# A change to a kernel

A Trainium2 kernel in raw Bass. Each change is traced through the code before it is run; then its result is given, and at the end why.

## The inputs

From the reference program:

~~~python
kernel_name = 'mk_seq_postln_d2_jaxref_r4_8dbd4f'
~~~

The reference program's inputs, by name, type and shape:

~~~text
L0_attn_u: float32 [1, 4096, 256]
L0_attn_W_in: float32 [1160, 256]
L0_attn_conv_w: float32 [640, 1, 4]
L0_attn_conv_b: float32 [640]
L0_attn_dt_bias: float32 [8]
L0_attn_A_log: float32 [8]
L0_attn_D: float32 [8]
L0_attn_norm_w: float32 [512]
L0_attn_W_out: float32 [256, 512]
L0_ffn_cn_w1: float32 [256, 256]
L0_ffn_cn_b1: float32 [256]
L0_ffn_cn_w2: float32 [256, 128]
L0_ffn_cn_b2: float32 [128]
L0_ffn_cn_w3: float32 [128, 64]
L0_ffn_cn_b3: float32 [64]
L0_ffn_cn_w4: float32 [64, 1]
L0_ffn_cn_b4: float32 [1]
L0_ffn_gc_w1: float32 [256, 128]
L0_ffn_gc_b1: float32 [128]
L0_ffn_gc_w2: float32 [128, 64]
L0_ffn_gc_b2: float32 [64]
L0_ffn_gc_w3: float32 [64, 1]
L0_ffn_gc_b3: float32 [1]
L0_ffn_adaptive_range: float32 [1]
L1_attn_w_in: float32 [512, 256]
L1_attn_b_in: float32 [512]
L1_attn_w_dt: float32 [256, 256]
L1_attn_b_dt: float32 [256]
L1_attn_A_log: float32 [256, 16]
L1_attn_w_B: float32 [16, 256]
L1_attn_b_B: float32 [16]
L1_attn_w_C: float32 [16, 256]
L1_attn_b_C: float32 [16]
L1_attn_D: float32 [256]
L1_attn_w_out: float32 [256, 256]
L1_attn_b_out: float32 [256]
L1_attn_gamma: float32 [256]
L1_attn_beta: float32 [256]
L1_ffn_ln_gamma: float32 [256]
L1_ffn_ln_beta: float32 [256]
L1_ffn_fc1_q: int32 [256, 1024]
L1_ffn_fc1_scales: float32 [2, 1024]
L1_ffn_fc1_bias: float32 [1024]
L1_ffn_fc2_q: int32 [1024, 256]
L1_ffn_fc2_scales: float32 [8, 256]
L1_ffn_fc2_bias: float32 [256]
~~~

## The kernel

This version passes the check below. Parts that the changes do not touch are left out, as marked.

~~~python
import concourse.bass as bass
from concourse import mybir
from contextlib import ExitStack
F32 = mybir.dt.float32
F32R = mybir.dt.float32r
BF16 = mybir.dt.bfloat16
I32 = mybir.dt.int32
ALU = mybir.AluOpType
ACT = mybir.ActivationFunctionType
P = 128
T, DM = 4096, 256
TB = 512
NB = T // TB
CH = 128
NC = TB // CH
KD = DM // P
DI, DS, NH, HD, TAPS = 512, 64, 8, 64, 4
NX = (DI + 2 * DS) // P
DIN = 2 * DI + 2 * DS + P
NS = 16
FF = 1024
KF = FF // P
EPS = 1e-5
COLUMNS = [("cn_b1", KD), ("cn_b2", 1), ("cn_b3", 1), ("cn_w4", 1), ("gc_b1", 1), ("gc_b2", 1), ("gc_w3", 1),
# ... lines 25 to 27 left out
EVERYWHERE = [("cn_b4", 1), ("gc_b3", 1), ("adaptive_range", 1), ("c_gamma", DM), ("c_beta", DM)]
DMAS = 16
def passes(e, out, pairs):
    for n, (w, x) in enumerate(pairs):
        i = e.matmul(out, w, x, start=(n == 0), stop=(n == len(pairs) - 1))
    return i
def build(nc, d, out, scratch):
    with ExitStack() as ctx:
        def new_sem(name):
            return ctx.enter_context(nc.semaphore(name))
        step = new_sem("apart")
        def sb(name, shape, dt=F32, within=ctx):
            return within.enter_context(nc.sbuf_tensor(name, shape, dt))
        ident, ones = (sb(n, [P, P]) for n in ("ident", "ones"))
        mhalf, sign = sb("mhalf", [P, NC]), sb("sign", [P, 1])
        px = ctx.enter_context(ExitStack())
        x1T = px.enter_context(nc.sbuf_tensor("x1T", [P, KD, T], F32, side="right"))
        nets = sb("nets", [P, KD, TB])
# ... lines 46 to 48 left out
        columns, everywhere = sb("columns", [P, sum(n for _, n in COLUMNS)]), sb("everywhere", [P, sum(n for _, n in EVERYWHERE)])
        vec_at = {}
# ... lines 51 to 55 left out
        cn_b1, cn_b2, cn_b3, cn_b4 = (vec_at[n] for n in ("cn_b1", "cn_b2", "cn_b3", "cn_b4"))
        gc_b1, gc_b2, gc_b3, rng = (vec_at[n] for n in ("gc_b1", "gc_b2", "gc_b3", "adaptive_range"))
        cw4 = sb("cw4", [P, P])
        gw3 = sb("gw3", [64, P])
        hb4, hg3 = sb("hb4", [P, 1]), sb("hg3", [P, 1])
        def rows(v):
            return v.rearrange("(k p) n -> p k n", p=P)
        parts = sb("parts", [P, KD, NB])
        def after(e, s, count):
            if count > 0:
                e.wait_ge(s, count)
# ... lines 67 to 70 left out
        def first_layer():
# ... lines 72 to 78 left out
            def sem(name):
                return new_sem("s_" + name)
# ... lines 81 to 84 left out
            MD = DI // P
            W_h, W_l = a("W_h", [P, KD, DIN], F32R), a("W_l", [P, KD, DIN], F32R)
            W_out = a("W_out", [P, MD, DM])
            cw, cb, nw = vec_at["conv_w"].rearrange("p (m j) -> p m j", m=NX), vec_at["conv_b"], vec_at["norm_w"]
            dt_bias, Dcol, negA = vec_at["dt_bias"], vec_at["a_D"], a("negA", [P, 1])
            zeros = a("zeros", [P, CH])
            uT, u = a("uT", [P, KD, TB]), a("u", [P, NC, DM])
            uh, ul = two("uh", [P, KD, TB], F32R), two("ul", [P, KD, TB], F32R)
            raw, xf, C2, zs = a("raw", [P, NX, TB + TAPS - 1]), two("xf", [P, NX, TB]), two("C2", [P, TB]), two("zs", [P, MD, TB])
            va, vl, vd, dt, da = (a(n, [P, TB]) for n in ("r_va", "r_vl", "r_vd", "r_dt", "r_da"))
            E_ = vd
            dtT = two("dtT", [P, NC, NH])
            abc, Ebc = two("abc", [P, NH, CH]), two("Ebc", [P, MD, CH])
            L, M = a("L", [P, NH, CH]), a("M", [P, NH, CH])
            xs, xd, Bt, CE = two("xs", [P, DI]), a("xd", [P, DI]), two("Bt", [P, DS]), two("CE", [P, MD, CH])
            S, Sd, Sb = a("S", [P, MD, HD]), a("Sd", [P, MD, HD]), a("Sb", [P, MD, P])
            sq, sq2, sq1 = a("sq", [P, MD, CH]), a("sq2", [P, 2, CH]), a("sq1", [P, CH])
            ssn, rms = two("ssn", [P, 1]), two("rms", [P, 1])
            r = two("r", [P, NC, DM])
# ... lines 104 to 185 stand in the diff
                    e.dma_start(u[:, :, :], d["u"].rearrange("(n p) f -> p n f", p=P)[:, b * NC:(b + 1) * NC, :]).then_inc(ld_u, DMAS)
                def copy_C(b):
                    e.wait_ge(a_silu, 5 * b + 1)
                    after(e, p_CE, 4 * (b - 1))
# ... lines 190 to 192 left out
                def store_rows(b):
                    e.wait_ge(v_E, 5 * b + 5)
                    for tile, to, done in ((da, scratch["decays"], st_a), (E_, scratch["ramps"], st_E)):
                        e.dma_start(to[b * NC:(b + 1) * NC, :, :].rearrange("c h t -> h c t"),
                                    tile[0:NH, :].rearrange("h (c t) -> h c t", c=NC)).then_inc(done, DMAS)
                def load_rows(g):
# ... lines 199 to 201 left out
                    after(e, v_L, 2 * (g - 1))
                    e.dma_start(abc[g % 2][:, :, :], scratch["decays"][g:g + 1, :, :].to_broadcast([P, NH, CH])).then_inc(ld_a[g % 2], DMAS)
                    after(e, p_CE, g - 1)
                    after(e, p_Sd, g - 1)
# ... lines 206 to 217 stand in the diff
                            load_rows(NC * it + j + 2)
                        if j == 0 and live(it + 2):
                            load_uT(it + 2)
                        if j == 1:
                            load_u(it)
                        if j == 1 and live(it + 1):
                            copy_C(it + 1)
                        if j == 2 and live(it + 1):
# ... lines 226 to 246 stand in the diff
                    e.wait_ge(a_silu, 5 * b + 1)
                    e.wait_ge(ld_C2, 2 * DMAS * (b + 1))
# ... lines 249 to 255 stand in the diff
                    e.matmul(b_bc[:, P:2 * P], xf[b % 2][0:DS, NX - 1, ts], C2[b % 2][0:DS, ts], start=True, stop=True).then_inc(pe_pre, 1)
                    e.wait_ge(a_silu, 5 * b + 5)
                    after(e, v_xs, g)
                    for m in range(MD):
                        i = e.transpose(b_xt[:, m * P:(m + 1) * P], xf[b % 2][:, m, ts], ident[:, :])
                    i.then_inc(pe_pre, 1)
# ... lines 262 to 267 stand in the diff
                        i = e.matmul(b_y[:, m * CH:(m + 1) * CH], Sb[:, m, :], CE[g % 2][:, m, :], start=False, stop=False, skip_group_check=True)
                    i.then_inc(pe_off, 1)
                def within(b, j):
                    g = NC * b + j
                    e.wait_ge(v_M, g + 1)
                    e.wait_ge(v_xs, g + 1)
                    for h in range(NH):
                        m, half = h // 2, (h % 2) * HD
                        i = e.matmul(b_y[half:half + HD, m * CH:(m + 1) * CH], xs[g % 2][:, h * HD:(h + 1) * HD], M[:, h, :],
                                     start=False, stop=True, skip_group_check=True)
                    i.then_inc(pe_y, 1)
                def summary(b, j):
                    g = NC * b + j
# ... lines 281 to 286 stand in the diff
                    i.then_inc(pe_new, 1)
# ... lines 288 to 293 stand in the diff
                        i = e.matmul(b_op[:, 0:DM], zs[b % 2][:, m, ts], W_out[:, m, :], start=(m == 0), stop=(m == MD - 1))
                    i.then_inc(pe_op, 1)
                def turn_out(g):
                    e.wait_ge(a_n, g + 1)
                    after(e, v_S, min(NC * (g // NC + 2), NB * NC))
                    if g < NC * (NB - 1):
                        after(e, a_tx, g)
# ... lines 301 to 308 stand in the diff
                for it in range(NB + 1):
                    for j in range(NC):
                        if live(it):
                            carried(it, j)
# ... lines 313 to 320 left out
                        if 0 < NC * it + j <= NB * NC:
# ... lines 322 to 339 left out
            def scalar(e):
                def split_u(b):
                    e.wait_ge(ld_uT, DMAS * (b + 1))
                    after(e, pe_p, 10 * (b - 1))
# ... lines 344 to 370 stand in the diff
                    e.wait_ge(a_raw, 11 * b + 2 * i + 2)
                    e.activation(from_[:, :], from_[:, :], ACT.Identity, bias=cb[:, m:m + 1], scale=cw[:, m, TAPS - 1:TAPS]).then_inc(a_raw, 1)
                def silu_conv(b, i):
                    e.wait_ge(v_conv, 15 * b + 3 * i + 3)
                    e.activation(xf[b % 2][:, CONV[i], :], xf[b % 2][:, CONV[i], :], ACT.Silu).then_inc(a_silu, 1)
# ... lines 376 to 382 stand in the diff
                    after(e, pe_new, g - 1)
                    if j == 0:
                        e.activation(dtT[b % 2][:, :, :].rearrange("p c h -> p (c h)"), b_bc[:, 256:256 + NC * NH], ACT.Copy).then_inc(a_dtT, 1)
                    e.activation(Bt[g % 2][:, :], b_bc[:, 0:DS], ACT.Copy).then_inc(a_Bt, 1)
                def spread_S(g):
                    e.wait_ge(v_S, g + 1)
                    e.wait_ge(pe_off, g + 1)
                    e.activation(Sb[0:HD, :, 0:HD], S[0:HD, :, :], ACT.Copy)
                    e.activation(Sb[HD:P, :, HD:P], S[HD:P, :, :], ACT.Copy).then_inc(a_S, 1)
                def direct(b, j):
                    g = NC * b + j
                    after(e, v_g, g)
                    if j == 0:
                        e.wait_ge(a_silu, 5 * b + 5)
                    for m in range(MD):
                        i = e.activation(b_y[:, m * CH:(m + 1) * CH], xf[b % 2][:, m, j * CH:(j + 1) * CH], ACT.Copy, scale=Dcol[:, m:m + 1])
                    i.then_inc(a_Dx, 1)
                def square(b, j):
                    g = NC * b + j
                    e.wait_ge(v_g, g + 1)
                    after(e, p_sq, 2 * g - 1)
                    e.activation(sq[:, :, :], zs[b % 2][:, :, j * CH:(j + 1) * CH], ACT.Square).then_inc(a_sq, 1)
                def normalize(b):
                    e.wait_ge(p_ln, 4 * b + 4)
                    for c in range(NC):
                        e.activation(r[b % 2][:, c, :], r[b % 2][:, c, :], ACT.Identity, bias=nb[:, c:c + 1], scale=rs[:, c:c + 1]).then_inc(a_n, 1)
# ... lines 409 to 431 stand in the diff
                        if j == 0 and live(nxt):
                            row_parts(nxt)
                            halo(nxt)
                            evac_conv(nxt, 0)
                            row_logs(nxt)
                        if j == 1 and live(nxt):
                            row_decay(nxt)
                            silu_conv(nxt, 0)
                            evac_conv(nxt, 2)
                        if j == 2 and live(nxt + 1):
                            split_u(nxt + 1)
                        if j == 2 and live(nxt):
                            evac_conv(nxt, 4)
                            silu_conv(nxt, 2)
                        if j == 3 and live(nxt):
                            silu_conv(nxt, 4)
# ... lines 448 to 469 left out
                        if j == 3 and live(nxt):
                            silu_z(nxt, 1)
# ... lines 472 to 477 left out
                        if j == 3 and live(nxt):
                            silu_z(nxt, 2)
                        if j == 3 and it > 0:
                            evac_out(NC * (it - 1) + 3)
                        if j == 3 and live(nxt):
# ... lines 483 to 489 stand in the diff
                    for n, t in enumerate(range(TAPS - 2, -1, -1)):
                        after(e, v_conv, 15 * b + 3 * i + n if n else 0)
# ... lines 492 to 502 stand in the diff
                    e.wait_ge(v_E, 5 * b + 4)
                    e.memset(da[:, :].rearrange("p (c t) -> p c t", c=NC)[:, :, 0:1], 0.0).then_inc(v_E, 1)
                def inputs(b, j):
                    g = NC * b + j
                    e.wait_ge(pe_pre, 2 * g + 2)
                    e.wait_ge(a_dtT, b + 1)
                    after(e, pe_y, g - 1)
                    after(e, p_xd, g - 1)
                    e.tensor_tensor(heads(xs[g % 2][:, :]), heads(b_xt[:, :]), by_head(dtT[b % 2][:, j, :], HD), ALU.mult).then_inc(v_xs, 1)
                def decays(g):
                    e.wait_ge(ld_a[g % 2], DMAS * (g // 2 + 1))
                    after(e, p_xd, g)
                    after(e, v_M, g)
                    for half in (0, 1):
                        hs = slice(half * NH // 2, (half + 1) * NH // 2)
                        e.tensor_tensor_scan(L[:, hs, :].rearrange("p h t -> p (h t)"), abc[g % 2][:, hs, :].rearrange("p h t -> p (h t)"), b_id[:, :],
                                             zeros[:, 0:1], ALU.mult, ALU.add).then_inc(v_L, 1)
                def mask(g):
# ... lines 521 to 523 left out
                    e.wait_ge(a_Bt, g + 1)
                    e.tensor_tensor(M[:, :, :], L[:, :, :], b_bc[:, P:2 * P].rearrange("p (o t) -> p o t", o=1).to_broadcast([P, NH, CH]), ALU.mult).then_inc(v_M, 1)
                def state(g):
                    e.wait_ge(pe_new, g + 1)
                    e.wait_ge(p_Sd, g + 1)
                    after(e, a_S, g)
                    e.tensor_tensor(S[:, :, :].rearrange("p m f -> p (m f)"), Sd[:, :, :].rearrange("p m f -> p (m f)"), b_new[:, 0:MD * HD], ALU.add).then_inc(v_S, 1)
                def gate(b, j):
                    g = NC * b + j
                    part = zs[b % 2][:, :, j * CH:(j + 1) * CH]
                    e.wait_ge(pe_y, g + 1)
                    e.wait_ge(a_z, 4 * b + 4)
                    e.tensor_tensor(part, b_y[:, :].rearrange("p (m t) -> p m t", m=MD), part, ALU.mult).then_inc(v_g, 1)
                def mean_square(g):
                    e.wait_ge(pe_op, g + 1)
                    after(e, p_rms, g - 1)
                    e.tensor_scalar(ssn[g % 2][:, :], b_op[:, DM:DM + 1], 1.0 / DI, EPS, ALU.mult, ALU.add).then_inc(v_ssn, 1)
                def residual(g):
                    b, j = g // NC, g % NC
                    e.wait_ge(p_rms, g + 1)
                    e.wait_ge(ld_u, DMAS * (b + 1))
                    after(e, pe_tx, g - 7)
                    e.scalar_tensor_tensor(r[b % 2][:, j, :], b_op[:, 0:DM], rms[g % 2][:, 0:1], u[:, j, :], ALU.mult, ALU.add).then_inc(v_r, 1)
                    e.wait_ge(v_r, g + 1)
                    e.bn_stats(st[:, j, :], r[b % 2][:, j, :]).then_inc(v_st, 1)
                    e.wait_ge(v_st, 2 * g + 1)
                    e.sem_inc(step, 1)
                    e.bn_aggr(mv[:, j, :], st[:, j, :]).then_inc(v_st, 1)
# ... lines 552 to 563 stand in the diff
                    for j in range(NC):
                        g = NC * it + j
                        if live(it):
                            inputs(it, j)
                            mask(g)
                        if 0 <= g - 2 < NB * NC:
                            residual(g - 2)
                        if live(nxt) and j > 0:
                            conv(nxt, (1, 3, 4)[j - 1])
# ... lines 573 to 575 left out
                        if live(nxt) and j < 2:
                            conv(nxt, (0, 2)[j])
                        if live(nxt) and j == 0:
                            soft_err(nxt)
                        if live(nxt) and j == 2:
                            ramps(nxt)
                        if g + 1 < NB * NC:
                            decays(g + 1)
                        if 0 < g <= NB * NC:
# ... lines 585 to 603 stand in the diff
                    e.wait_ge(ld_C2, 2 * DMAS * (b + 1))
                    after(e, pe_off, g - 1)
                    e.sem_inc(step, 1)
                    e.tensor_tensor(CE[g % 2][:, :, :], Ebc[g % 2][:, :, :],
                                    C2[b % 2][:, j * CH:(j + 1) * CH].rearrange("p (o t) -> p o t", o=1).to_broadcast([P, MD, CH]), ALU.mult).then_inc(p_CE, 1)
                def decayed(g):
# ... lines 610 to 613 left out
                    e.tensor_tensor(heads(xd[:, :]), heads(xs[g % 2][:, :]), L[:, :, CH - 1:CH].to_broadcast([P, NH, HD]), ALU.mult).then_inc(p_xd, 1)
                def state(g):
                    after(e, v_S, g)
                    e.wait_ge(p_CE, g + 1)
                    e.sem_inc(step, 1)
                    e.tensor_tensor(Sd[:, :, :], S[:, :, :], Ebc[g % 2][:, :, CH - 1:CH].to_broadcast([P, MD, HD]), ALU.mult).then_inc(p_Sd, 1)
                def squares(g):
                    e.wait_ge(a_sq, g + 1)
                    e.sem_inc(step, 1)
                    e.tensor_tensor(sq2[:, :, :], sq[:, 0:2, :], sq[:, 2:4, :], ALU.add).then_inc(p_sq, 1)
                    e.wait_ge(p_sq, 2 * g + 1)
                    after(e, pe_op, g)
                    e.sem_inc(step, 1)
                    e.tensor_tensor(sq1[:, :], sq2[:, 0, :], sq2[:, 1, :], ALU.add).then_inc(p_sq, 1)
                def root(g):
# ... lines 629 to 631 left out
                    e.tensor_tensor(rms[g % 2][:, :], ssn[g % 2][:, :], mhalf[:, 0:1], ALU.pow).then_inc(p_rms, 1)
                def norm(b):
                    e.wait_ge(v_st, 8 * b + 8)
                    after(e, a_n, 4 * b)
                    e.sem_inc(step, 1)
                    e.tensor_scalar(ve[:, :], mv[:, :, 1], EPS, None, ALU.add).then_inc(p_ln, 1)
                    e.wait_ge(p_ln, 4 * b + 1)
                    e.sem_inc(step, 1)
                    e.tensor_tensor(rs[:, :], ve[:, :], mhalf[:, :], ALU.pow).then_inc(p_ln, 1)
                    e.wait_ge(p_ln, 4 * b + 2)
                    e.sem_inc(step, 1)
                    e.tensor_tensor(nb[:, :], mv[:, :, 0], rs[:, :], ALU.mult).then_inc(p_ln, 1)
# ... lines 644 to 651 stand in the diff
                    nxt = it + 1
                    for j in range(NC):
                        g = NC * it + j
# ... lines 655 to 663 left out
                        if 0 < g <= NB * NC:
# ... lines 665 to 686 left out
        bias, ones64 = sb("bias", [64, 3 * DM], F32R), sb("ones64", [64, P], F32R)
        xc = sb("xc", [P, KD, TB])
        s12, zgs = sb("s12", [P, 4 * KD * TB]), sb("zgs", [P, 2, NC * DM])
        va, vl, dtc1, uc1 = (s12[:, q * KD * TB:(q + 1) * KD * TB].rearrange("p (k t) -> p k t", k=KD) for q in range(4))
# ... lines 691 to 696 left out
        pe_x, pe_d, pe_bc, pe_z, a_x, a_d, a_bc, a_sp, a_z, v_ve, v_lo, p_vs, p_vt, p_u, st_B = (d_sem(n) for n in (
# ... lines 698 to 700 left out
        def coupling():
# ... lines 702 to 708 left out
            def sem(name):
                return new_sem("c_" + name)
# ... lines 711 to 719 left out
            c_m1, c_m2, c_m3, c_m4, c_bt, c_bT, c_gp = (sem(n) for n in ("m1", "m2", "m3", "m4", "bt", "bT", "gp"))
            c_h1, c_h2, c_h3, c_tn, c_n, c_xT, c_ga = (sem(n) for n in ("h1", "h2", "h3", "tn", "n", "xT", "ga"))
            c_cs, c_tw, c_o1, c_st, c_gv, c_w = (sem(n) for n in ("cs", "tw", "o1", "st", "gv", "w"))
            c_o0, c_sx, c_ln, c_pz = (sem(n) for n in ("o0", "sx", "ln", "pz"))
            c_row, ld = sem("row"), sem("ld")
            c_tok = [sem("tok0"), sem("tok1")]
# ... lines 726 to 739 left out
            def src(b, y):
                return (x1T[:, :, tokens(b)], oa[b % 4][:, :, :], ob[b % 4][:, :, :])[y]
            def dst(b, y):
# ... lines 743 to 752 left out
            def sync(e):
                e.wait_ge(c_pz, 1)
                for to, what in loaded:
                    e.dma_start(to, what).then_inc(ld, DMAS)
                for b in range(NB):
                    e.wait_ge(c_n, 4 * b + 4)
                    e.dma_start(x2_tokens[:, b * NC:(b + 1) * NC, :], x2s[b % 2][:, :, :]).then_inc(c_tok[b % 2], DMAS)
                    if b == NB - 2:
                        e.wait_ge(a_bc, 2)
                        e.dma_start(scratch["B_rows"][:, 0:TB], Bf[NS:2 * NS, :]).then_inc(st_B, DMAS)
                        e.wait_ge(st_B, DMAS)
                        for n in range(4):
                            e.dma_start(Bb[n][:, :], scratch["B_rows"][n:n + 1, 0:TB].to_broadcast([P, TB])).then_inc(ld_B[n], DMAS)
# ... lines 766 to 768 left out
                for q in (0, 1):
                    e.wait_ge(c_tok[q], DMAS * NB // 2)
                e.wait_ge(c_row, DMAS * NB)
                for n in range(4):
                    e.wait_ge(ld_B[n], DMAS)
            def tensor(e):
                def first(w, b, y):
# ... lines 776 to 779 left out
                    for m in range(KD):
# ... lines 781 to 783 left out
                        passes(e, b_1[m][:, :], [(cn_w1[:, k, m * P:(m + 1) * P], src(b, y)[:, k, :]) for k in range(KD)]).then_inc(c_m1, 1)
                def second(w, b, y):
# ... lines 786 to 790 left out
                    passes(e, b_2[:, :], [(cn_w2[:, k, :], h1[n % 2][:, k, :]) for k in range(KD)]).then_inc(c_m2, 1)
# ... lines 792 to 813 left out
                def to_channels(b):
# ... lines 815 to 819 left out
                    if b == 6:
                        e.wait_ge(a_z, 2)
# ... lines 822 to 827 left out
                def x_first():
                    e.wait_ge(ld, DMAS * len(loaded))
                    for m in range(KD):
                        e.wait_ge(c_xT, 2 * 2 + m + 1)
                        passes(e, b_x[m][:, :], [(w_xz[:, k, m * P:(m + 1) * P], x1T[:, k, 0:TB]) for k in range(KD)]).then_inc(pe_x, 1)
                def d_first():
                    e.wait_ge(a_x, 2)
                    for m in range(KD):
                        e.wait_ge(c_xT, 2 * 4 + m + 1)
                        passes(e, b_x[m][:, :], [(w_dt[:, k, m * P:(m + 1) * P], xc[:, k, :]) for k in range(KD)]).then_inc(pe_d, 1)
                def bc_first():
                    e.wait_ge(c_h2, place[6, 2] + 1)
                    passes(e, b_2[0:64, :], [(w_bc[:, k, :, :].rearrange("p g n -> p (g n)"), xc[:, k, :]) for k in range(KD)]).then_inc(pe_bc, 1)
                def z_first(p):
                    e.wait_ge(c_w, 12)
                    e.wait_ge(c_xT, 11 + p)
                    for c in (0, 1):
                        to = b_x[p][:, c * DM:(c + 1) * DM]
# ... lines 846 to 850 left out
                def global_net(w):
                    if w == 0:
                        e.wait_ge(c_gv, 2)
                        passes(e, b_x[0][:, 0:1], [(gc_w1[:, k, :], mean[:, k:k + 1]) for k in range(KD)]).then_inc(c_gp, 1)
# ... lines 855 to 981 left out
            def vector(e):
# ... lines 983 to 991 left out
                def lower(b, y):
                    n = place[b, y]
                    base = dst(b, y)[:, 1, :] if y == 2 else src(b, y)[:, 1, :]
# ... lines 995 to 1026 left out
                def weights(w):
# ... lines 1028 to 1058 left out
                def soft_err():
                    e.wait_ge(a_sp, 3)
                    e.scalar_tensor_tensor(flat(uc[0]), flat(uc[0]), -1.0, flat(va), ALU.add, ALU.subtract).then_inc(v_ve, 1)
                    e.wait_ge(v_ve, 1)
                    e.tensor_tensor(flat(vl), flat(vl), flat(uc[0]), ALU.subtract).then_inc(p_vs, 1)
                    e.wait_ge(p_vs, 1)
                    e.tensor_tensor(flat(dtc[0]), flat(dtc[0]), flat(vl), ALU.add).then_inc(p_vt, 1)
# ... lines 1066 to 1082 left out
            def pool(e):
                def upper_half(b, y):
                    n = place[b, y]
                    base = dst(b, y)[:, 0, :] if y == 2 else src(b, y)[:, 0, :]
# ... lines 1087 to 1118 left out
                for g in range(2):
                    e.wait_ge(c_pz, g + 2)
                    e.affine_select(out=sel_f, in_=sel_f, compare_op=ALU.not_equal, fill=1.0,
                                    base=-32 * g, pattern=[[-1, NS], [0, P]], channel_multiplier=1).then_inc(c_pz, 1)
# ... lines 1123 to 1140 left out
        with ExitStack() as pd:
# ... lines 1142 to 1161 left out
            a_a, a_hs, a_zs, a_gt, a_n3, a_xn, a_x3, a_ft, a_up, a_fs, a_n6 = (d_sem("a_" + n) for n in (
                "a", "hs", "zs", "gt", "n3", "xn", "x3", "ft", "up", "fs", "n6"))
            v_s, v_g, v_gate, v_pre, v_l3, v_l4, v_l6, v_x3b = (d_sem("v_" + n) for n in ("s", "g", "gate", "pre", "l3", "l4", "l6", "x3b"))
            p_b, p_l3, p_xb, p_gam, p_add, p_l4, p_l6 = (d_sem("p_" + n) for n in ("b", "l3", "xb", "gam", "add", "l4", "l6"))
# ... lines 1166 to 1201 left out
            def tensor(e):
# ... lines 1203 to 1217 left out
                def z_proj(b, p):
# ... lines 1219 to 1222 left out
                    for c in (0, 1):
                        to = p_m[1 - p][:, c * DM:(c + 1) * DM]
# ... lines 1225 to 1258 left out
                def out_proj(b, p):
# ... lines 1260 to 1263 left out
                    for c in (0, 1):
                        to = to_bank[:, c * DM:(c + 1) * DM]
# ... lines 1266 to 1286 left out
                def down_proj(b, c, half):
                    to = p_m[0 if c < 2 else 2][:, (c % 2) * DM:(c % 2 + 1) * DM]
# ... lines 1289 to 1335 left out
            def scalar(e):
# ... lines 1337 to 1377 left out
                def silu_z(b):
                    e.wait_ge(a_z, 2 * b + 2)
                    e.activation(zg[b % 2][:, :, :].rearrange("p c f -> p (c f)"), zg[b % 2][:, :, :].rearrange("p c f -> p (c f)"), ACT.Silu).then_inc(a_zs, 1)
# ... lines 1381 to 1408 left out
                def silu_up(b):
                    for h in (0, 1):
                        part = flat(f_h[:, h * KF // 2:(h + 1) * KF // 2, :])
# ... lines 1412 to 1461 left out
            def vector(e):
# ... lines 1463 to 1473 left out
                def gate(b):
                    e.wait_ge(a_zs, b + 1)
                    e.wait_ge(pe_y, NS * b + NS)
                    for p in (0, 1):
                        part = zg[b % 2][:, 2 * p:2 * p + 2, :].rearrange("p c f -> p (c f)")
# ... lines 1479 to 1519 left out
                def soft_err(b):
                    e.wait_ge(a_sp, 3 * b + 3)
                    e.scalar_tensor_tensor(flat(uc[b % 2]), flat(uc[b % 2]), -1.0, flat(va), ALU.add, ALU.subtract).then_inc(v_ve, 1)
# ... lines 1523 to 1544 left out
            def pool(e):
# ... lines 1546 to 1618 left out
                def soft_fix(b):
                    e.wait_ge(a_sp, 3 * b + 2)
                    e.wait_ge(v_ve, b + 1)
                    e.sem_inc(step, 1)
                    e.tensor_tensor(flat(vl), flat(vl), flat(uc[b % 2]), ALU.subtract).then_inc(p_vs, 1)
# ... lines 1624 to 1667 left out
def kernel(**inputs):
# ... lines 1669 to 1679 left out
    down = {"cn_b1": a[F0 + "cn_b1"], "cn_b2": a[F0 + "cn_b2"], "cn_b3": np.tile(a[F0 + "cn_b3"], 2), "cn_w4": np.tile(a[F0 + "cn_w4"].reshape(-1), 2),
            "gc_b1": a[F0 + "gc_b1"], "gc_b2": a[F0 + "gc_b2"], "gc_w3": a[F0 + "gc_w3"],
            "conv_b": a[L0 + "conv_b"], "conv_w": a[L0 + "conv_w"], "norm_w": a[L0 + "norm_w"],
            "dt_bias": np.tile(a[L0 + "dt_bias"], P // NH), "A_log": np.tile(a[L0 + "A_log"], P // NH), "a_D": np.repeat(a[L0 + "D"], HD),
# ... lines 1684 to 1688 left out
    W = a[L0 + "W_in"]
    arrays = {
        "u": a[L0 + "u"][0], "uT": a[L0 + "u"][0].T, "W_inT": np.concatenate([np.tile(W[DI + NX * P:], (P // NH, 1)), W[2 * DI:DI + NX * P], W[DI:2 * DI], W[:DI]]).T, "W_outT": a[L0 + "W_out"].T,
# ... lines 1692 to 1706 left out
~~~

## The check

Each version is built for the chip and then run in the instruction-level simulator with its race detector on. The run must end, and the outputs must be finite and agree with the reference within bounds. A version can fail by a data race, a semaphore race, a deadlock, NaN or inf, wrong values, a read of memory that it has not written, or a refusal by the build. The simulator fills memory that was never written with NaN and refuses most reads of bytes that still belong to an earlier tile. The race detector takes semaphore waits and drains, with what follows from them, as order. Queue order serves between TensorE's matmuls and transposes, except in the row-tile case below; on another engine it does not order a compute instruction's write after an earlier compute instruction's read, whatever the distance. It also counts as data races, when nothing orders them, two engines on one PSUM bank and 32-partition quadrant, reads included; two matmuls from different row tiles of one tiling mode into one bank and quadrant; and two Pool instructions in which different Q7 cores both read or both write the same 16 partitions, the cores being counted from each operand's start partition. A wait on an engine's compute instruction covers its earlier compute instructions. Most reads of SBUF or PSUM bytes last written under another tensor's name are refused, padding included.

## Change 1, to the kernel above

~~~diff
--- before.py
+++ after.py
@@ -104,82 +104,31 @@
             st, mv, ve, rs, nb = (a(n, sh) for n, sh in (("st1", [P, NC, 6]), ("mv1", [P, NC, 2]), ("ve1", [P, NC]), ("rs1", [P, NC]), ("nb1", [P, NC])))
             b_p, b_id, b_xt, b_bc, b_y, b_new, b_op = [bank("b_p0"), bank("b_p1")], bank("b_id"), bank("b_xt"), bank("b_bc"), bank("b_y"), bank("b_new"), bank("b_op")
             pe_p, pe_pre, pe_off, pe_y, pe_new, pe_op, pe_tx = (sem("pe_" + n) for n in ("p", "pre", "off", "y", "new", "op", "tx"))
-            a_uh, a_row, a_raw, a_silu, a_z, a_dtT, a_Bt, a_S, a_Dx, a_sq, a_n, a_tx = (sem("a_" + n) for n in (
-                "uh", "row", "raw", "silu", "z", "dtT", "Bt", "S", "Dx", "sq", "n", "tx"))
+            s_ul, s_row, s_fix = (sem(n) for n in ("ul", "row", "fixed"))
+            a_uh, a_raw, a_silu, a_z, a_dtT, a_Bt, a_S, a_Dx, a_sq, a_n, a_tx = (sem("a_" + n) for n in (
+                "uh", "raw", "silu", "z", "dtT", "Bt", "S", "Dx", "sq", "n", "tx"))
             v_conv, v_ve, v_E, v_xs, v_L, v_M, v_S, v_g, v_ssn, v_r, v_st = (sem("v_" + n) for n in (
                 "conv", "ve", "E", "xs", "L", "M", "S", "g", "ssn", "r", "st"))
-            p_ul, p_row, p_CE, p_xd, p_Sd, p_sq, p_rms, p_ln = (sem("p_" + n) for n in ("ul", "row", "CE", "xd", "Sd", "sq", "rms", "ln"))
+            p_CE, p_xd, p_Sd, p_sq, p_rms, p_ln = (sem("p_" + n) for n in ("CE", "xd", "Sd", "sq", "rms", "ln"))
             ld_uT, ld_u, st_a, st_E, ld_C2 = (sem(n) for n in ("ld_uT", "ld_u", "st_a", "st_E", "ld_C2"))
             ld_a, ld_E = [sem("ld_a0"), sem("ld_a1")], [sem("ld_E0"), sem("ld_E1")]
-            consts = 5
-            c_sem, v_sem, w_sem, wa_sem, wa_act, wv = (sem(n) for n in ("const", "vectors", "weights", "wa_sem", "wa_act", "wv"))
-            vectors = [(everywhere, d["everywhere"].rearrange("(a n) -> a n", a=1).to_broadcast([P, everywhere.shape[1]])),
-                       (columns, d["columns"])]
+            ld_col, ld_all, ld_W, ld_Wo, w_sem = (sem("ld_" + n) for n in ("columns", "everywhere", "W_in", "W_out", "nets"))
+            p_const, p_Wo, a_W, a_negA, a_id, v_init, v_negA, v_W = (sem(n) for n in (
+                "consts", "W_out", "W_h", "expA", "diag", "zeroed", "negA", "W_l"))
             early = [(cn_w1, rows(d["cn_w1"])), (cn_w2, rows(d["cn_w2"])),
                      (cn_w3[:, :], d["cn_w3"]), (gc_w1, rows(d["gc_w1"])), (gc_w2[:, :], d["gc_w2"])]
             W_in = x1T[:, :, 0:DIN]
-            with nc.Block() as block:
-                @block.sync
-                def _(e):
-                    for dst, src in vectors:
-                        e.dma_start(dst[:, :], src).then_inc(v_sem, DMAS)
-                    e.dma_start(W_in, rows(d["W_inT"])).then_inc(wa_sem, DMAS)
-                    e.dma_start(W_out[:, :, :], rows(d["W_outT"])).then_inc(wa_sem, DMAS)
-                    for dst, src in early:
-                        e.dma_start(dst, src).then_inc(w_sem, DMAS)
-                    e.wait_ge(v_sem, DMAS * len(vectors))
-                    e.wait_ge(wa_sem, 2 * DMAS)
-                    e.wait_ge(w_sem, DMAS * len(early))
-                @block.scalar
-                def _(e):
-                    e.wait_ge(v_sem, DMAS * len(vectors))
-                    e.activation(negA[:, :], vec_at["A_log"], ACT.Exp).then_inc(wa_act, 1)
-                    e.wait_ge(wa_sem, 2 * DMAS)
-                    for k in range(KD):
-                        e.activation(W_h[:, k, :], W_in[:, k, :], ACT.Copy).then_inc(wa_act, 1)
-                    e.wait_ge(c_sem, consts + 1)
-                    for c in range(NC):
-                        e.activation(b_id[:, c * CH:(c + 1) * CH], ident[:, :], ACT.Copy)
-                @block.vector
-                def _(e):
-                    e.memset(S[:, :, :], 0.0)
-                    e.memset(Sb[:, :, :], 0.0)
-                    e.memset(zeros[:, :], 0.0)
-                    e.memset(raw[:, :, TB:TB + TAPS - 1], 0.0)
-                    e.wait_ge(v_sem, DMAS * len(vectors))
-                    e.tensor_copy(cw4[:, :], vec_at["cn_w4"].to_broadcast([P, P]))
-                    e.tensor_copy(gw3[:, :], vec_at["gc_w3"][0:64, :].to_broadcast([64, P]))
-                    e.tensor_scalar(hb4[:, :], cn_b4, 0.5, None, ALU.mult)
-                    e.tensor_scalar(hg3[:, :], gc_b3, 0.5, None, ALU.mult)
-                    e.wait_ge(wa_act, 1)
-                    e.tensor_scalar(negA[:, :], negA[:, :], -1.0, None, ALU.mult)
-                    e.wait_ge(c_sem, consts + 1)
-                    for k in range(KD):
-                        e.wait_ge(wa_act, 2 + k)
-                        e.tensor_tensor(W_l[:, k, :], W_in[:, k, :], W_h[:, k, :].bitcast(F32), ALU.subtract)
-                @block.gpsimd
-                def _(e):
-                    e.memset(ident[:, :], 0.0).then_inc(c_sem, 1)
-                    for full, value in ((ones, 1.0), (mhalf, -0.5), (sign, 1.0)):
-                        e.memset(full[:, :], value).then_inc(c_sem, 1)
-                    e.wait_ge(c_sem, consts - 1)
-                    e.sem_inc(c_sem, 1)
-                    e.affine_select(out=ident[:, :], in_=ident[:, :], compare_op=ALU.not_equal, fill=1.0,
-                                    base=0, pattern=[[-1, P]], channel_multiplier=1).then_inc(c_sem, 1)
-                    e.affine_select(out=sign[:, :], in_=sign[:, :], compare_op=ALU.is_ge, fill=-1.0,
-                                    base=P // 2 - 1, pattern=[[0, 1]], channel_multiplier=-1)
-                    e.wait_ge(v_sem, DMAS * len(vectors))
-                    e.wait_ge(wa_sem, 2 * DMAS)
-                    for k in range(MD):
-                        e.tensor_scalar(W_out[:, k, :], W_out[:, k, :], nw[:, k:k + 1], None, ALU.mult)
+            W_part = slice(0, 2 * P), slice(2 * P, 6 * P), slice(6 * P, 10 * P)
             CONV = (4, 0, 1, 2, 3)
             def tx_bank(g):
                 return b_new if g < NC * (NB - 1) else (b_new, b_xt, b_bc, b_y)[g % NC]
-            def conv_bank(i):
-                return b_p[(1 + i) % 2]
+            def conv_bank(b, i):
+                return b_p[(1 + i) % 2] if b > 0 else (b_p[1], b_new, b_op, b_y, b_xt)[i]
+            def z_bank(b, m):
+                return b_p[m % 2] if b > 0 else (b_p[0], b_p[1], b_new, b_op)[m]
             def sync(e):
                 def load_uT(b):
-                    after(e, p_ul, b)
+                    after(e, s_ul, b)
                     e.dma_start(uT[:, :, :], rows(d["uT"])[:, :, b * TB:(b + 1) * TB]).then_inc(ld_uT, DMAS)
                 def load_u(b):
                     after(e, v_r, 4 * b)
@@ -206,12 +155,22 @@
                     for half in (0, 1):
                         e.dma_start(Ebc[g % 2][half * DS:(half + 1) * DS, :, :],
                                     scratch["ramps"][g:g + 1, :, :].rearrange("o (m q) t -> o m q t", q=2)[:, :, half, :].to_broadcast([DS, MD, CH])).then_inc(ld_E[g % 2], DMAS)
+                def load_W(part):
+                    e.dma_start(W_in[:, :, W_part[part]], rows(d["W_inT"])[:, :, W_part[part]]).then_inc(ld_W, DMAS)
+                e.dma_start(columns[:, :], d["columns"]).then_inc(ld_col, DMAS)
+                load_W(0)
                 load_uT(0)
+                load_W(1)
+                load_W(2)
+                e.dma_start(W_out[:, :, :], rows(d["W_outT"])).then_inc(ld_Wo, DMAS)
                 load_uT(1)
+                e.dma_start(everywhere[:, :], d["everywhere"].rearrange("(a n) -> a n", a=1).to_broadcast([P, everywhere.shape[1]])).then_inc(ld_all, DMAS)
+                store_rows(0)
                 copy_C(0)
-                store_rows(0)
                 load_rows(0)
                 load_rows(1)
+                for dst, src in early:
+                    e.dma_start(dst, src).then_inc(w_sem, DMAS)
                 for it in range(NB):
                     for j in range(NC):
                         if j < 2:
@@ -226,21 +185,30 @@
                             store_rows(it + 1)
                         if j >= 2 and live(it + 1):
                             load_rows(NC * it + j + 2)
+                e.wait_ge(w_sem, DMAS * len(early))
             def tensor(e):
                 def project(b, i):
                     if i == 0:
                         e.wait_ge(a_uh, b + 1)
-                        e.wait_ge(p_ul, b + 1)
-                    if i < 2:
-                        after(e, a_z, 4 * (b - 1) + 3 + i)
+                        e.wait_ge(s_ul, b + 1)
+                    if b == 0:
+                        e.wait_ge(a_W, 1 if i < 2 else 2 if i < 6 else 3)
+                        e.wait_ge(v_W, 1 if i < 2 else 2 if i < 6 else 3)
+                        if i == 6:
+                            e.wait_ge(s_row, 3)
+                        elif i > 6:
+                            e.wait_ge(v_conv, 3 * (i - 6))
+                    elif i < 2:
+                        after(e, a_z, 1 + i if b == 1 else 4 * (b - 1) + 3 + i)
                     elif i == 2:
-                        e.wait_ge(a_row, 6 * b + 2)
+                        e.wait_ge(s_row, 6 * b + 2)
                     elif i < 8:
                         e.wait_ge(v_conv, 15 * b + 3 * (i - 2))
                     else:
                         e.wait_ge(a_z, 4 * b + i - 7)
                     ws = slice(i * P, (i + 1) * P)
-                    passes(e, b_p[i % 2][:, :], [(w[:, k, ws], x[b % 2][:, k, :]) for w, x in ((W_h, uh), (W_l, uh), (W_h, ul)) for k in range(KD)]).then_inc(pe_p, 1)
+                    to = b_p[0] if i == 0 else conv_bank(b, i - 1) if i < 6 else z_bank(b, i - 6)
+                    passes(e, to[:, :], [(w[:, k, ws], x[b % 2][:, k, :]) for w, x in ((W_h, uh), (W_l, uh), (W_h, ul)) for k in range(KD)]).then_inc(pe_p, 1)
                 def prepare(b, j):
                     g = NC * b + j
                     ts = slice(j * CH, (j + 1) * CH)
@@ -249,7 +217,8 @@
                     after(e, v_M, g)
                     after(e, a_Bt, g)
                     if j == 0:
-                        e.wait_ge(p_row, 2 * b + 2)
+                        e.wait_ge(p_const, 6)
+                        e.wait_ge(s_fix, 2 * b + 2)
                         for c in range(NC):
                             e.transpose(b_bc[:, 256 + c * NH:256 + (c + 1) * NH], dt[0:NH, c * CH:(c + 1) * CH], ident[0:NH, 0:NH])
                     e.transpose(b_bc[:, 0:P], xf[b % 2][:, NX - 1, ts], ident[:, :])
@@ -262,6 +231,7 @@
                 def carried(b, j):
                     g = NC * b + j
                     e.wait_ge(a_Dx, g + 1)
+                    e.wait_ge(v_init, 4)
                     after(e, a_S, g)
                     e.wait_ge(p_CE, g + 1)
                     for m in range(MD):
@@ -281,6 +251,8 @@
                     e.wait_ge(a_Bt, g + 1)
                     e.wait_ge(p_xd, g + 1)
                     after(e, a_tx, NC * (b - 1))
+                    if g == 0:
+                        e.wait_ge(a_z, 4)
                     for half in (0, 1):
                         i = e.matmul(b_new[half * HD:(half + 1) * HD, 0:MD * HD], Bt[g % 2][:, :],
                                      xd[:, :].rearrange("p (m q f) -> p m q f", m=MD, q=2)[:, :, half, :], start=True, stop=True, skip_group_check=True)
@@ -288,6 +260,7 @@
                 def project_out(g):
                     b, ts = g // NC, slice((g % NC) * CH, (g % NC + 1) * CH)
                     e.wait_ge(p_sq, 2 * g + 2)
+                    e.wait_ge(p_Wo, MD)
                     after(e, v_r, g)
                     e.matmul(b_op[:, DM:DM + 1], sq1[:, :], ones[:, 0:1], start=True, stop=True)
                     for m in range(MD):
@@ -301,8 +274,6 @@
                     for k in range(KD):
                         i = e.transpose(tx_bank(g)[:, k * P:(k + 1) * P], r[g // NC % 2][:, g % NC, k * P:(k + 1) * P], ident[:, :])
                     i.then_inc(pe_tx, 1)
-                e.wait_ge(a_uh, 1)
-                e.matmul(b_y[:, :], W_h[:, 0, 0:P], uh[0][:, 0, :], start=True, stop=True)
                 for i in range(10):
                     project(0, i)
                 prepare(0, 0)
@@ -344,27 +315,33 @@
                     e.activation(uh[b % 2][:, :, :], uT[:, :, :], ACT.Copy).then_inc(a_uh, 1)
                 def row_parts(b):
                     e.wait_ge(pe_p, 10 * b + 1)
-                    after(e, p_row, 2 * b)
+                    after(e, s_fix, 2 * b)
                     after(e, v_ve, b)
-                    e.activation(va[:, :], b_p[0][:, :], ACT.Abs, bias=dt_bias[:, 0:1]).then_inc(a_row, 1)
+                    e.activation(va[:, :], b_p[0][:, :], ACT.Abs, bias=dt_bias[:, 0:1]).then_inc(s_row, 1)
                     after(e, pe_pre, 8 * (b - 1) + 1)
-                    e.activation(dt[:, :], b_p[0][:, :], ACT.Relu, bias=dt_bias[:, 0:1]).then_inc(a_row, 1)
+                    e.activation(dt[:, :], b_p[0][:, :], ACT.Relu, bias=dt_bias[:, 0:1]).then_inc(s_row, 1)
                 def row_logs(b):
-                    e.wait_ge(a_row, 6 * b + 2)
-                    e.activation(va[:, :], va[:, :], ACT.Exp, scale=-1.0).then_inc(a_row, 1)
-                    e.wait_ge(a_row, 6 * b + 3)
-                    e.activation(vl[:, :], va[:, :], ACT.Ln, bias=1.0).then_inc(a_row, 1)
+                    e.wait_ge(s_row, 6 * b + 2)
+                    e.activation(va[:, :], va[:, :], ACT.Exp, scale=-1.0).then_inc(s_row, 1)
+                    if b == 0:
+                        evac_conv(0, 0)
+                    e.wait_ge(s_row, 6 * b + 3)
+                    e.activation(vl[:, :], va[:, :], ACT.Ln, bias=1.0).then_inc(s_row, 1)
                     after(e, st_E, DMAS * b)
-                    e.activation(vd[:, :], va[:, :], ACT.Identity, bias=1.0).then_inc(a_row, 1)
+                    if b > 0:
+                        e.activation(vd[:, :], va[:, :], ACT.Identity, bias=1.0).then_inc(s_row, 1)
                 def row_decay(b):
-                    e.wait_ge(p_row, 2 * b + 2)
+                    if b == 0:
+                        e.preload_act_table_set("exp_and_others")
+                        e.wait_ge(v_negA, 1)
+                    e.wait_ge(s_fix, 2 * b + 2)
                     after(e, st_a, DMAS * b)
-                    e.activation(da[:, :], dt[:, :], ACT.Exp, scale=negA[:, 0:1]).then_inc(a_row, 1)
+                    e.activation(da[:, :], dt[:, :], ACT.Exp, scale=negA[:, 0:1]).then_inc(s_row, 1)
                 def halo(b):
                     after(e, v_conv, 15 * b)
                     e.activation(raw[:, :, 0:TAPS - 1], raw[:, :, TB:TB + TAPS - 1], ACT.Copy).then_inc(a_raw, 1)
                 def evac_conv(b, i):
-                    m, from_ = CONV[i], conv_bank(i)
+                    m, from_ = CONV[i], conv_bank(b, i)
                     e.wait_ge(pe_p, 10 * b + i + 2)
                     e.wait_ge(a_raw, 11 * b + 1)
                     e.activation(raw[:, m, TAPS - 1:TB + TAPS - 1], from_[:, :], ACT.Copy).then_inc(a_raw, 1)
@@ -376,7 +353,7 @@
                 def silu_z(b, m):
                     e.wait_ge(pe_p, 10 * b + 7 + m)
                     after(e, pe_op, 4 * (b - 1))
-                    e.activation(zs[b % 2][:, m, :], b_p[m % 2][:, :], ACT.Silu).then_inc(a_z, 1)
+                    e.activation(zs[b % 2][:, m, :], z_bank(b, m)[:, :], ACT.Silu).then_inc(a_z, 1)
                 def evac_B(b, j):
                     g = NC * b + j
                     e.wait_ge(pe_pre, 2 * g + 1)
@@ -409,23 +386,40 @@
                 def evac_out(g):
                     e.wait_ge(pe_tx, g + 1)
                     e.activation(x1T[:, :, g * CH:(g + 1) * CH], tx_bank(g)[:, 0:DM].rearrange("p (k t) -> p k t", k=KD), ACT.Copy).then_inc(a_tx, 1)
+                def split_W(part):
+                    e.wait_ge(ld_W, DMAS * (part + 1))
+                    e.activation(W_h[:, :, W_part[part]], W_in[:, :, W_part[part]], ACT.Copy).then_inc(a_W, 1)
+                e.wait_ge(ld_col, DMAS)
+                e.activation(negA[:, :], vec_at["A_log"], ACT.Exp).then_inc(a_negA, 1)
+                e.wait_ge(p_const, 6)
+                for c in range(NC):
+                    i = e.activation(b_id[:, c * CH:(c + 1) * CH], ident[:, :], ACT.Copy)
+                i.then_inc(a_id, 1)
+                e.wait_ge(v_init, 4)
+                halo(0)
+                split_W(0)
                 split_u(0)
+                split_W(1)
+                split_W(2)
                 row_parts(0)
-                halo(0)
-                evac_conv(0, 0)
                 row_logs(0)
+                row_decay(0)
                 evac_conv(0, 1)
-                row_decay(0)
+                evac_conv(0, 2)
                 silu_conv(0, 0)
+                evac_conv(0, 3)
+                silu_conv(0, 1)
+                evac_conv(0, 4)
                 split_u(1)
-                silu_conv(0, 1)
-                for i in (2, 3, 4):
-                    evac_conv(0, i)
-                    silu_conv(0, i)
-                for m in range(MD):
-                    silu_z(0, m)
+                silu_z(0, 0)
+                silu_conv(0, 2)
+                silu_z(0, 1)
+                silu_conv(0, 3)
+                silu_z(0, 2)
+                silu_conv(0, 4)
                 evac_B(0, 0)
                 direct(0, 0)
+                silu_z(0, 3)
                 for it in range(NB + 1):
                     nxt = it + 1
                     for j in range(NC):
@@ -483,7 +477,7 @@
                             silu_z(nxt, 3)
             def vector(e):
                 def conv(b, i):
-                    m, acc = CONV[i], conv_bank(i)
+                    m, acc = CONV[i], conv_bank(b, i)
                     e.wait_ge(a_raw, 11 * b + 2 * i + 3)
                     if i == 0:
                         after(e, pe_y, 4 * (b - 1))
@@ -492,11 +486,11 @@
                         to = xf[b % 2][:, m, :] if t == 0 else acc[:, :]
                         e.scalar_tensor_tensor(to, raw[:, m, t:t + TB], cw[:, m, t:t + 1], acc[:, :], ALU.mult, ALU.add).then_inc(v_conv, 1)
                 def soft_err(b):
-                    e.wait_ge(a_row, 6 * b + 5)
+                    e.wait_ge(s_row, 6 * b + 5)
                     e.scalar_tensor_tensor(vd[:, :], vd[:, :], -1.0, va[:, :], ALU.add, ALU.subtract).then_inc(v_ve, 1)
                 def ramps(b):
-                    e.wait_ge(a_row, 6 * b + 6)
-                    e.wait_ge(p_row, 2 * b + 2)
+                    e.wait_ge(s_row, 6 * b + 6)
+                    e.wait_ge(s_fix, 2 * b + 2)
                     for c in range(NC):
                         ts = slice(c * CH, (c + 1) * CH)
                         e.tensor_tensor_scan(E_[:, ts], da[:, ts], zeros[:, :], ones[:, 0:1], ALU.mult, ALU.add).then_inc(v_E, 1)
@@ -552,12 +546,48 @@
                 def add_tokens(b):
                     e.wait_ge(a_tx, NC * (b + 1))
                     e.reduce_sum(parts[:, :, b], x1T[:, :, b * TB:(b + 1) * TB], mybir.AxisListType.X)
+                def low_W(part):
+                    e.wait_ge(a_W, part + 1)
+                    e.tensor_tensor(W_l[:, :, W_part[part]], W_in[:, :, W_part[part]], W_h[:, :, W_part[part]].bitcast(F32), ALU.subtract).then_inc(v_W, 1)
+                def first_low_u():
+                    e.wait_ge(a_uh, 1)
+                    e.tensor_tensor(ul[0][:, :, :], uT[:, :, :], uh[0][:, :, :].bitcast(F32), ALU.subtract).then_inc(s_ul, 1)
+                def first_plus_one():
+                    e.wait_ge(s_row, 3)
+                    e.tensor_scalar(vd[:, :], va[:, :], 1.0, None, ALU.add).then_inc(s_row, 1)
+                def first_fix():
+                    e.wait_ge(v_ve, 1)
+                    e.wait_ge(s_row, 5)
+                    e.tensor_tensor(vl[:, :], vl[:, :], vd[:, :], ALU.subtract).then_inc(s_fix, 1)
+                    e.wait_ge(s_fix, 1)
+                    e.tensor_tensor(dt[:, :], dt[:, :], vl[:, :], ALU.add).then_inc(s_fix, 1)
+                def net_columns():
+                    e.wait_ge(ld_col, DMAS)
+                    e.wait_ge(ld_all, DMAS)
+                    e.tensor_copy(cw4[:, :], vec_at["cn_w4"].to_broadcast([P, P]))
+                    e.tensor_copy(gw3[:, :], vec_at["gc_w3"][0:64, :].to_broadcast([64, P]))
+                    e.tensor_scalar(hb4[:, :], cn_b4, 0.5, None, ALU.mult)
+                    e.tensor_scalar(hg3[:, :], gc_b3, 0.5, None, ALU.mult)
+                e.memset(raw[:, :, TB:TB + TAPS - 1], 0.0).then_inc(v_init, 1)
+                e.memset(S[:, :, :], 0.0).then_inc(v_init, 1)
+                e.memset(Sb[:, :, :], 0.0).then_inc(v_init, 1)
+                e.memset(zeros[:, :], 0.0).then_inc(v_init, 1)
+                e.wait_ge(a_negA, 1)
+                e.tensor_scalar(negA[:, :], negA[:, :], -1.0, None, ALU.mult).then_inc(v_negA, 1)
+                low_W(0)
+                first_low_u()
+                low_W(1)
+                first_plus_one()
+                e.wait_ge(v_init, 4)
+                soft_err(0)
+                low_W(2)
                 conv(0, 0)
-                conv(0, 1)
-                soft_err(0)
+                first_fix()
+                e.wait_ge(p_const, 6)
                 ramps(0)
-                for i in (2, 3, 4):
+                for i in (1, 2, 3, 4):
                     conv(0, i)
+                e.wait_ge(a_id, 1)
                 decays(0)
                 for it in range(NB + 1):
                     nxt = it + 1
@@ -585,19 +615,36 @@
                             mean_square(g - 1)
                         if j == 0 and it > 1:
                             add_tokens(it - 2)
+                        if j == 1 and it == NB:
+                            net_columns()
             def pool(e):
+                def constants():
+                    e.memset(ident[:, :], 0.0).then_inc(p_const, 1)
+                    for full, value in ((ones, 1.0), (mhalf, -0.5), (sign, 1.0)):
+                        e.memset(full[:, :], value).then_inc(p_const, 1)
+                    e.wait_ge(p_const, 4)
+                    e.sem_inc(p_const, 1)
+                    e.affine_select(out=ident[:, :], in_=ident[:, :], compare_op=ALU.not_equal, fill=1.0,
+                                    base=0, pattern=[[-1, P]], channel_multiplier=1).then_inc(p_const, 1)
+                    e.affine_select(out=sign[:, :], in_=sign[:, :], compare_op=ALU.is_ge, fill=-1.0,
+                                    base=P // 2 - 1, pattern=[[0, 1]], channel_multiplier=-1).then_inc(p_const, 1)
+                def scale_W_out():
+                    e.wait_ge(ld_col, DMAS)
+                    e.wait_ge(ld_Wo, DMAS)
+                    for k in range(MD):
+                        e.tensor_scalar(W_out[:, k, :], W_out[:, k, :], nw[:, k:k + 1], None, ALU.mult).then_inc(p_Wo, 1)
                 def low_u(b):
                     e.wait_ge(a_uh, b + 1)
                     e.sem_inc(step, 1)
-                    e.tensor_tensor(ul[b % 2][:, :, :], uT[:, :, :], uh[b % 2][:, :, :].bitcast(F32), ALU.subtract).then_inc(p_ul, 1)
+                    e.tensor_tensor(ul[b % 2][:, :, :], uT[:, :, :], uh[b % 2][:, :, :].bitcast(F32), ALU.subtract).then_inc(s_ul, 1)
                 def soft_fix(b):
                     e.wait_ge(v_ve, b + 1)
-                    e.wait_ge(a_row, 6 * b + 5)
-                    e.sem_inc(step, 1)
-                    e.tensor_tensor(vl[:, :], vl[:, :], vd[:, :], ALU.subtract).then_inc(p_row, 1)
-                    e.wait_ge(p_row, 2 * b + 1)
-                    e.sem_inc(step, 1)
-                    e.tensor_tensor(dt[:, :], dt[:, :], vl[:, :], ALU.add).then_inc(p_row, 1)
+                    e.wait_ge(s_row, 6 * b + 5)
+                    e.sem_inc(step, 1)
+                    e.tensor_tensor(vl[:, :], vl[:, :], vd[:, :], ALU.subtract).then_inc(s_fix, 1)
+                    e.wait_ge(s_fix, 2 * b + 1)
+                    e.sem_inc(step, 1)
+                    e.tensor_tensor(dt[:, :], dt[:, :], vl[:, :], ALU.add).then_inc(s_fix, 1)
                 def ramped(b, j):
                     g = NC * b + j
                     e.wait_ge(ld_E[g % 2], 2 * DMAS * (g // 2 + 1))
@@ -644,8 +691,8 @@
                     e.wait_ge(p_ln, 4 * b + 3)
                     e.sem_inc(step, 1)
                     e.tensor_scalar(nb[:, :], nb[:, :], -1.0, None, ALU.mult).then_inc(p_ln, 1)
-                low_u(0)
-                soft_fix(0)
+                constants()
+                scale_W_out()
                 low_u(1)
                 ramped(0, 0)
                 for it in range(NB + 1):
~~~

### Trace

**Step 1. The diff by hunk.**
- Setup: `a_row`, `p_row`, `p_ul` become `s_row`, `s_fix`, `s_ul`. New `ld_col`, `ld_all`, `ld_W`, `ld_Wo`, `p_const`, `p_Wo`, `a_W`, `a_negA`, `a_id`, `v_init`, `v_negA`, `v_W`. The preliminary `nc.Block` goes. `W_part` cuts W_in into columns 0:256, 256:768, 768:1280. For block 0, `conv_bank` and `z_bank` spread over b_p, b_new, b_op, b_y, b_xt.
- Sync: `load_W` three times, W_out, vectors, nets; `store_rows(0)` moves before `copy_C(0)`.
- Tensor: new waits in `project`, `prepare`, `carried`, `summary`, `project_out`; the warm matmul on b_y goes.
- Scalar: `split_W`, the b_id fill, `preload_act_table_set`, a new opening order.
- Vector: memsets, `low_W`, `first_low_u`, `first_plus_one`, `first_fix`, `net_columns`.
- Pool: constants, W_out scaling; first `low_u` and `soft_fix` leave.

**Step 2. Mixed increments on the renamed semaphores.** Does s_row meet a wait ambiguously, now that vector increments it? Block 0: Abs makes 1, Relu 2, Exp 3 after waiting for 2. Only then can `Ln` and `first_plus_one` increment, each behind a wait for 3. Waits on s_row in block 0 are 2, 3, 5, 6; none is 4. Five needs both, whichever comes first. `row_decay(0)` waits `s_fix` 2, which follows `s_row` 5, so its increment is the sixth. Block 1 follows in scalar's program after that.
s_ul: vector's increment makes 1. `load_uT(1)` waits for it, `split_u(1)` waits for that load, and Pool's `low_u(1)` waits `a_uh` 2, so 2 follows 1. s_fix: vector makes 1 and 2; Pool's block 1 waits `s_row` 11, later than `row_decay(0)`. All three counts are unambiguous.

**Step 3. The W_in loads.** Sync issues, with nothing waited between them:
`load_W(0)`, `load_uT(0)`, `load_W(1)`, `load_W(2)`.
`load_uT(0)` has `after(e, s_ul, 0)`, which emits no wait. Each load does `.then_inc(ld_W, DMAS)` on the one semaphore. The reader is
`e.wait_ge(ld_W, DMAS * (part + 1))`, thresholds 16, 32, 48.
Can threshold 16 be met by something other than load 0's sixteen increments? The Trainium skill's DMA page says a DMA runs over up to 16 engines that finish independently, each posting its own increment, and that two DMAs in flight on one semaphore let an earlier count fill from the later DMA. It also says completion is not FIFO per issuing engine. So fifteen from load 0 and one from load 1 satisfy 16. Then `W_h[:, :, 0:256]` is copied from `W_in[:, :, 0:256]` while part of it is unlanded. Threshold 32 has the same defect with load 2. Only 48 is a total.
Does another wait close it? Before `split_W(0)` scalar waits `ld_col`, `p_const` 6 and `v_init` 4; none names load_W(0). `load_W(1)` is not gated on a consumer of load 0. The removed block waited `wa_sem` at `2 * DMAS`, the total of both loads. Elsewhere the partial waits on `ld_a[g % 2]` and `ld_E[g % 2]` use alternating semaphores. Here nothing separates the increments: a wait which different increments can meet.

**Step 4. The other loads.** `ld_col`, `ld_all`, `ld_Wo` have one DMA each. `w_sem` is waited as the total of five. `ld_uT` 16 is met before `load_uT(1)`, which waits `s_ul` 1. These close.

**Step 5. Banks in block 0.** Tensor writes b_p[0], b_p[1], b_new, b_op, b_y, b_xt for i = 0..5, then z in b_p[0], b_p[1], b_new, b_op for i = 6..9.
- i=6 reuses b_p[0]: `s_row` 3 follows Abs and Relu.
- i=7, 8, 9 wait `v_conv` 3, 6, 9, the last reads of those banks by conv 0, 1, 2.
- `project(1, 0)` and `(1, 1)` wait `a_z` 1 and 2, which free b_p[0] and b_p[1].
- `summary` at g=0 waits `a_z` 4 for b_new. b_op in `project_out(0)` comes after `p_sq`, whose square waits on `gate`, which waits `a_z` 4.
- b_y: `direct(0, 0)` waits `a_silu` 5, after the convolution reads. b_xt transposes wait `a_silu` 5 also.

**Step 6. The lost matmul on b_y.** `carried` uses `start=False` over scalar-written data, so the written bits must be set. `project(0, 4)` writes b_y, all 512 columns, 128 partitions, with `start` on its first pass. That sets them, replacing the removed matmul.

**Step 7. Deadlock.** Scalar: split_W(0), split_u(0), split_W(1), split_W(2), row_parts. Vector reaches `first_plus_one` after `low_W(1)`, needing `s_row` 3; Exp supplies it, as `pe_p` 1 needs only part 0. `evac_conv(0, 0)` inside `row_logs` also needs only part 0. Vector then gets 5 after Ln, does `soft_err`, `low_W(2)`, conv(0,0), `first_fix`; this frees `row_decay(0)`, then ramps. `store_rows(0)` needs only `v_E` 5. Scalar evacuates 1 to 4 before `split_u(1)`, whose load waits only `s_ul`. `project` 9 needs v_conv 9, whose evacuations precede it. No cycle appears.

**Step 8. First readers of constants and memory.** `halo(0)` waits `v_init` 4, so the raw tail is zeroed. `decays(0)` waits `a_id`. `ramps(0)` waits `p_const` 6 for ones. Conv's cw is ordered through `a_negA`, after `ld_col`. `p_const`: four memsets, a gated `sem_inc` to 5, ident's select 6, sign's 7. `net_columns` waits both vector loads. x1T is rewritten by `evac_out` only after tensor consumed W_h and W_l behind `v_W` 3. W_out scaling is covered by `p_Wo` MD. `preload_act_table_set` is not documented in the printed lines; no fault rests on it.

**Step 9. Weighing.** Buffers, banks and queue order hold. The one fault is `ld_W`: three ungated loads share a semaphore with partial waits at 16 and 32. It is present on every schedule as a possible mixing of increments, and the first wait is near the start. It implies a possible stale read as well, but the semaphore itself is the ambiguous object, so a semaphore race is expected to be reported. Remaining doubt is whether the detector orders completions within one queue.

Verdict before the run: it fails with a semaphore race (chance of passing: 17 in 100).

### Result

The version failed with a semaphore race.

~~~text
SemaphoreRace: Activation (I-4955) waits for semaphore $150 s_ld_W_in >= 16, which can be met by SP (I-53) (incremented it to 16) and also by SP (I-56) (incremented it to 48): on hardware the wait may pass after either.
~~~

## Trying a fix

Step 3 found this fault. The message's `$150 s_ld_W_in >= 16` is Activation's wait in `split_W(0)`; I-53 and I-56 are SP's loads. Three semaphores keep the overlap, and two same-engine merges, `a_id` into `a_negA` and `v_negA` into `v_init`, offset the two extra.

~~~diff
--- before.py
+++ after.py
@@ -113,7 +113,8 @@
             ld_uT, ld_u, st_a, st_E, ld_C2 = (sem(n) for n in ("ld_uT", "ld_u", "st_a", "st_E", "ld_C2"))
             ld_a, ld_E = [sem("ld_a0"), sem("ld_a1")], [sem("ld_E0"), sem("ld_E1")]
-            ld_col, ld_all, ld_W, ld_Wo, w_sem = (sem("ld_" + n) for n in ("columns", "everywhere", "W_in", "W_out", "nets"))
-            p_const, p_Wo, a_W, a_negA, a_id, v_init, v_negA, v_W = (sem(n) for n in (
-                "consts", "W_out", "W_h", "expA", "diag", "zeroed", "negA", "W_l"))
+            ld_col, ld_all, ld_Wo, w_sem = (sem("ld_" + n) for n in ("columns", "everywhere", "W_out", "nets"))
+            ld_W = [sem("ld_W_in0"), sem("ld_W_in1"), sem("ld_W_in2")]
+            p_const, p_Wo, a_W, a_negA, v_init, v_W = (sem(n) for n in (
+                "consts", "W_out", "W_h", "expA", "zeroed", "W_l"))
             early = [(cn_w1, rows(d["cn_w1"])), (cn_w2, rows(d["cn_w2"])),
                      (cn_w3[:, :], d["cn_w3"]), (gc_w1, rows(d["gc_w1"])), (gc_w2[:, :], d["gc_w2"])]
@@ -157,5 +158,5 @@
                                     scratch["ramps"][g:g + 1, :, :].rearrange("o (m q) t -> o m q t", q=2)[:, :, half, :].to_broadcast([DS, MD, CH])).then_inc(ld_E[g % 2], DMAS)
                 def load_W(part):
-                    e.dma_start(W_in[:, :, W_part[part]], rows(d["W_inT"])[:, :, W_part[part]]).then_inc(ld_W, DMAS)
+                    e.dma_start(W_in[:, :, W_part[part]], rows(d["W_inT"])[:, :, W_part[part]]).then_inc(ld_W[part], DMAS)
                 e.dma_start(columns[:, :], d["columns"]).then_inc(ld_col, DMAS)
                 load_W(0)
@@ -334,5 +335,5 @@
                     if b == 0:
                         e.preload_act_table_set("exp_and_others")
-                        e.wait_ge(v_negA, 1)
+                        e.wait_ge(v_init, 5)
                     e.wait_ge(s_fix, 2 * b + 2)
                     after(e, st_a, DMAS * b)
@@ -388,5 +389,5 @@
                     e.activation(x1T[:, :, g * CH:(g + 1) * CH], tx_bank(g)[:, 0:DM].rearrange("p (k t) -> p k t", k=KD), ACT.Copy).then_inc(a_tx, 1)
                 def split_W(part):
-                    e.wait_ge(ld_W, DMAS * (part + 1))
+                    e.wait_ge(ld_W[part], DMAS)
                     e.activation(W_h[:, :, W_part[part]], W_in[:, :, W_part[part]], ACT.Copy).then_inc(a_W, 1)
                 e.wait_ge(ld_col, DMAS)
@@ -395,5 +396,5 @@
                 for c in range(NC):
                     i = e.activation(b_id[:, c * CH:(c + 1) * CH], ident[:, :], ACT.Copy)
-                i.then_inc(a_id, 1)
+                i.then_inc(a_negA, 1)
                 e.wait_ge(v_init, 4)
                 halo(0)
@@ -574,5 +575,5 @@
                 e.memset(zeros[:, :], 0.0).then_inc(v_init, 1)
                 e.wait_ge(a_negA, 1)
-                e.tensor_scalar(negA[:, :], negA[:, :], -1.0, None, ALU.mult).then_inc(v_negA, 1)
+                e.tensor_scalar(negA[:, :], negA[:, :], -1.0, None, ALU.mult).then_inc(v_init, 1)
                 low_W(0)
                 first_low_u()
@@ -588,5 +589,5 @@
                 for i in (1, 2, 3, 4):
                     conv(0, i)
-                e.wait_ge(a_id, 1)
+                e.wait_ge(a_negA, 2)
                 decays(0)
                 for it in range(NB + 1):
~~~

Each W_in part now has one DMA and one wait for its full 16, so no other load can fill the count. The merged counts come from one engine each, in program order: `a_negA` reaches 2 after the last diagonal copy, `v_init` reaches 5 after the negation. The semaphore total stays as it was. What remains is a fault elsewhere in the new opening that the first message hid, or a left-out use of a merged name. Chance of passing: 81 in 100.

The patched version passed the check.

The run confirms that one semaphore per `W_in` part removes the race and that no other fault shows in the simulator; the patched version was not run on a chip. This is a cure. The three loads stay ungated, so no overlap is given up. The merges into `a_negA` and `v_init` keep the same producers and add no order, but they are no part of the cure. The need to offset two semaphores rests on a total that left-out lines decide, and no run tested the merges alone.

## Why change 1 failed

The deciding rule is in the Trainium skill's DMA page: the engines of a DMA finish independently, so DMAs in flight on one semaphore can fill an earlier threshold. Before the change, the removed block waited for `2 * DMAS`, the total of both weight loads, which no mixture can meet early. On a chip (not run) the wait could pass before part 0 had landed, and stale `W_in` columns would enter `W_h`.

The trace in hindsight. Step 3 decided it, and its statement that only 48 is a total holds. Step 9's doubt, whether the detector orders completions within one queue, is settled: it does not treat them as ordered here. The pass is consistent, in the simulator, with the bank, deadlock and first-read findings of steps 5 to 8. The patched version retains the `preload_act_table_set` call on which step 8 rested no fault, so that call did not cause a refusal. The stale read in steps 3 and 9 is the same fault's consequence and goes with the repair.

To carry over. When one load is cut into pieces so that work can start early, check that each partial wait has its own semaphore, or that the next piece is not issued until the earlier count has been waited for; while the pieces are in flight together, a shared semaphore is sound only for the total.
